# A change to a kernel

A Trainium2 kernel in raw Bass. Each change is traced through the code before it is run; then its result is given, and at the end why.

## The inputs

From the reference program:

~~~python
kernel_name = 'mk_gnn_preln_d2_gnn_r16_6123b6'
~~~

The reference program's inputs, by name, type and shape:

~~~text
x: float32 [3125, 256]
src: int32 [100000]
dst: int32 [100000]
edge_weight: float32 [100000]
L0_gnn_W1: float32 [256, 256]
L0_gnn_b1: float32 [256]
L0_gnn_g1: float32 [256]
L0_gnn_be1: float32 [256]
L0_gnn_W2: float32 [256, 256]
L0_gnn_b2: float32 [256]
L0_gnn_g2: float32 [256]
L0_gnn_be2: float32 [256]
L0_gnn_Wp: float32 [256, 256]
L0_gnn_bp: float32 [256]
L1_gnn_W1: float32 [256, 512]
L1_gnn_attn_l1: float32 [8, 64]
L1_gnn_attn_r1: float32 [8, 64]
L1_gnn_W2: float32 [512, 256]
L1_gnn_attn_l2: float32 [1, 256]
L1_gnn_attn_r2: float32 [1, 256]
~~~

## The kernel

This version passes the check below. Parts that the changes do not touch are left out, as marked.

~~~python
from contextlib import ExitStack
import concourse.bass as bass
from concourse import mybir
F32 = mybir.dt.float32
I32 = mybir.dt.int32
BF16 = mybir.dt.bfloat16
F8 = mybir.dt.float8e4
ALU = mybir.AluOpType
ACT = mybir.ActivationFunctionType
AX = mybir.AxisListType.X
P = 128
N = 3125
NB = 25
NP = NB * P
LAST = N - (NB - 1) * P
E = 100000
CH = 256
NC = 391
EP = NC * CH
# ... lines 20 to 25 stand in the diff
BIG = 1.0e30
EPS = 1e-5
class Eng:
    def __init__(self, sem):
        self.sem, self.n, self.q, self.seen = sem, 0, [], {}
    def need(self, *toks):
        for t in toks:
            if t is None:
                continue
            sem, v = t
            if self.seen.get(id(sem), 0) < v:
                self.seen[id(sem)] = v
                self.q.append(lambda e, sem=sem, v=v: e.wait_ge(sem, v))
    def do(self, f, *toks):
        self.need(*toks)
        self.n += 1
        self.q.append(lambda e: f(e).then_inc(self.sem, 1))
        return self.sem, self.n
# ... lines 44 to 49 left out
class Landing:
    def __init__(self, sem):
        self.sem, self.n = sem, 0
    def go(self, eng, f, *toks):
        eng.need(*toks)
        self.n += 16
        eng.q.append(lambda e: f(e).then_inc(self.sem, 16))
        return self.sem, self.n
def program(nc, x, src, dst, ew, w1, b1, g1, be1, w2, b2, g2, be2, wp, bp,
            gw1, al1, ar1, gw2, al2, ar2, out):
    ctx = ExitStack()
    with ctx:
        def sb(name, shape, dt=F32):
            return ctx.enter_context(nc.sbuf_tensor(name, shape, dt))
        def psum(name, shape):
            return ctx.enter_context(nc.psum_tensor(name, shape, F32))
        def sem(name):
            return ctx.enter_context(nc.semaphore(name))
        def dram(name, shape, dt=F32):
            return nc.dram_tensor(name, shape, dt).ap()
        V, T, A, G, S = (Eng(sem(f"s_{n}")) for n in "vtags")
        lands = {}
        def land(name):
            if name not in lands:
                lands[name] = Landing(sem(f"l_{name}"))
            return lands[name]
        t0 = dram("t0", [NP, D])
        t1 = dram("t1", [NP, D])
        t2 = dram("t2", [NP, 2 * D])
        t3 = dram("t3", [NP, D])
        el_d = dram("el_d", [NP, 8])
        el2_d = dram("el2_d", [NP, 1])
# ... lines 82 to 92 stand in the diff
        a0 = sb("a0", [P, 13000])
        a1 = sb("a1", [P, NB, D])
        xres = sb("xres", [P, NB, D])
# ... lines 96 to 109 stand in the diff
        wps = sb("wps", [P, 2, D])
        gw1s = sb("gw1s", [P, 2, 528])
        gw2s = sb("gw2s", [P, 4, 258])
        vec = sb("vec", [P, 7, D])
        att1 = a0[:, 6400:7424].rearrange("p (i n) -> p i n", i=2)
        att2 = a0[:, 7424:7936].rearrange("p (i n) -> p i n", i=2)
        iota = sb("iota", [P, P])
        iotab = sb("iotab", [P, P], BF16)
        ident = sb("ident", [P, P])
# ... lines 119 to 129 stand in the diff
        exb = sb("exb", [P, 8, 16])
        yt = sb("yt", [P, 2, 512])
        stat = sb("stat", [P, NB, 6])
        mv = sb("mv", [P, NB, 2])
        rstd = sb("rstd", [P, NB])
        nmr = sb("nmr", [P, NB])
        nmu = sb("nmu", [P, NB])
# ... lines 137 to 144 left out
        cin = sb("cin", [P, 2, 8])
        ps = psum("ps", [P, 8 * 512])
        pbig = [ps[:, 1024 * i:1024 * (i + 1)] for i in range(3)]
        tp = [ps[:, 512 * i:512 * (i + 1)] for i in (4, 5)]
        mp = [ps[:, 512 * i:512 * (i + 1)] for i in (6, 7)]
        def bc(ap, shape):
            return ap.to_broadcast(shape)
# ... lines 152 to 158 stand in the diff
        c_id = G.do(lambda e: e.affine_select(out=ident[:, :], in_=ident[:, :], compare_op=ALU.not_equal, fill=1.0, base=0,
                                              pattern=[[-1, P]], channel_multiplier=1), c_z)
        c_on = G.do(lambda e: e.memset(ones[:, :], 1.0))
        c_zu = G.do(lambda e: e.memset(upper[:, :], 0.0))
        c_up = G.do(lambda e: e.affine_select(out=upper[:, :], in_=upper[:, :], compare_op=ALU.is_ge, fill=1.0, base=0,
                                              pattern=[[-1, P]], channel_multiplier=1), c_zu)
        ce = G.do(lambda e: e.memset(ends[:, 0:1], -1))
# ... lines 166 to 172 stand in the diff
            for lo, p0, pn in ((0, 0, P - 1), (EFULL, P - 1, 1)):
                n = J if pn > 1 else E - EFULL
                lt = land(name).go(S, lambda e, lo=lo, p0=p0, pn=pn, n=n: e.dma_start(
                    t[p0:p0 + pn, 0:n], d[lo:lo + pn * n].rearrange("(p n) -> p n", n=n)), dep)
            return lt
# ... lines 178 to 190 stand in the diff
        for t, d in ((w1s, w1), (w2s, w2), (wps, wp)):
            d_wt = land("wt").go(S, lambda e, t=t, d=d: e.dma_start(t[:, :, :], d.rearrange("(k p) n -> p k n", p=P)))
        land("wt").go(S, lambda e: e.dma_start(gw1s[:, :, 0:512], gw1.rearrange("(k p) n -> p k n", p=P)))
        land("wt").go(S, lambda e: e.dma_start(gw2s[:, :, 0:D], gw2.rearrange("(k p) n -> p k n", p=P)))
        for i, d in enumerate((b1, g1, be1, b2, g2, be2, bp)):
            d_wt = land("wt").go(S, lambda e, i=i, d=d: e.dma_start(vec[:, i, :], d.rearrange("(o n) -> o n", o=1).to_broadcast([P, D])))
        for i, d in enumerate((al1, ar1)):
            land("att").go(S, lambda e, i=i, d=d: e.dma_start(
# ... lines 199 to 206 left out
        def scale(b, dep):
# ... lines 208 to 212 left out
            for i in range(NB + max(lag for lag, _ in stages)):
                for lag, f in sorted(stages, key=lambda st: -st[0]):
                    if 0 <= i - lag < NB:
                        f(i - lag)
        GRP = 5
        def store(t, name, b, tok):
            if b % GRP == GRP - 1:
# ... lines 220 to 225 stand in the diff
        def first_norm(b):
# ... lines 227 to 295 stand in the diff
                k = s // P
                e.load(regs["b"], br[k:k + 1, s % P:s % P + 4])
            return e.snap(regs["b"][s % 4], min_val=0, max_val=NB - 1)
        def chunk_of(e, s):
            if s % 4 == 0:
                if "c" not in regs:
                    regs["c"] = [e.alloc_register(f"rc{i}") for i in range(4)]
# ... lines 303 to 346 stand in the diff
                t = None
# ... lines 348 to 383 stand in the diff
        dn = [0]
        tfree, yfree = [None, None], {}
        pfree = [None] * 8
        def bank(i):
            return ps[:, 512 * i:512 * (i + 1)]
        def turn(inp, K, y, slot, dep, shift=0.0):
# ... lines 390 to 397 left out
        def multiply(y, slot, K, ws, Nc, dep, pb, extra=0):
# ... lines 399 to 409 left out
        a1f = a1[:, :, :].rearrange("p b n -> p (b n)")
# ... lines 411 to 446 left out
        sti = a0[:, 10100:10100 + J].bitcast(I32)
        trb = [a0[:, o:o + 448].bitcast(BF16).rearrange("p (g e) -> p g e", e=P) for o in (10900, 12490)]
        M = {}
        jobs = []
        def job(f):
            jobs.append(f)
        def zeros():
            z = V.do(lambda e: e.memset(zer, -BIG), v_reg)
            hz = h_d.rearrange("e h -> (e h)").rearrange("(p n) -> p n", p=P)
            for i in range(4):
                land("hz").go(S, lambda e, i=i: e.dma_start(hz[:, 2 * J * i:2 * J * (i + 1)], zer), z)
            M["hz"] = land("hz").go(S, lambda e: e.dma_start(h2_d.rearrange("e h -> (e h)").rearrange("(p n) -> p n", p=P), zer[:, 0:J]), z)
            land("dp").go(S, lambda e: e.dma_start(dpn, edp_d[0:EP].rearrange("(p n) -> p n", n=J)), d_edp, v_reg)
# ... lines 460 to 469 stand in the diff
            def f():
                v = V.do(lambda e: e.tensor_tensor(ftmp[:, 0:n], g[:, k, 0:n], at[:, i, :], ALU.mult), d_wt, d_att, M.get("f"))
                M["f"] = V.do(lambda e: e.tensor_reduce(g[:, k, c:c + H], ftmp[:, 0:n].rearrange("p (h d) -> p h d", h=H), AX, ALU.add), v)
            return f
        for i in range(2):
            for k in range(2):
                job(fold(gw1s, att1, k, i, 512, 512 + 8 * i, 8))
# ... lines 477 to 479 left out
            def f():
                M["q", id(q)] = V.do(lambda e: e.tensor_tensor(q[:, :], dst_n[:, :], d, ALU.is_equal), M["dp"])
            return f
        def neg(o, q):
            def f():
                M["q", id(o)] = V.do(lambda e: e.tensor_scalar(o[:, :], q[:, :], BIG, -BIG, ALU.mult, ALU.add), M["q", id(q)])
            return f
        def least(i, q):
            def f():
                M["fl"] = V.do(lambda e: e.tensor_reduce(acol[:, i:i + 1], q[:, :], AX, ALU.min), M["q", id(q)])
            return f
        def passing():
# ... lines 492 to 496 left out
            M["pas"] = V.do(lambda e: e.memset(ct[:, 1, P:P + 1], -BIG))
        job(same(negh, dpn))
        job(same(negt, dnn))
        job(neg(negh, negh))
        job(neg(negt, negt))
        for i, q in enumerate((negh, negt)):
            job(least(i, q))
# ... lines 504 to 510 stand in the diff
            def f():
                for g in range(g0, g1):
                    m = min(P, J - P * g)
                    t = T.do(lambda e, g=g, m=m: e.transpose(mp[1][0:m, P * (g - g0):P * (g - g0 + 1)], o[:, P * g:P * g + m], ident[:, :]),
                             M["bits", n], M.get("t"))
                for g in range(g0, g1):
                    m = min(P, J - P * g)
                    v = V.do(lambda e, g=g, m=m: e.tensor_copy(trb[w][0:m, g, :], mp[1][0:m, P * (g - g0):P * (g - g0 + 1)]), t, M.get("p"))
                M["t"] = v
# ... lines 520 to 523 left out
        def rows_out(w, d):
            def f():
                land("tr").go(S, lambda e: e.dma_start(d[0:6 * P, :].rearrange("(g j) e -> j g e", j=P), trb[w][:, 0:6, :]), M["t"])
                M["tr"] = land("tr").go(S, lambda e: e.dma_start(d[6 * P:16 * NG, :], trb[w][0:16 * NG - 6 * P, 6, :]))
            return f
        job(pad)
        for w, (op, n, o, d) in enumerate(((ALU.bitwise_and, 127, slo, trlo_d), (ALU.arith_shift_right, 7, shi, trhi_d))):
            job(source_bits(op, n, o))
# ... lines 532 to 544 stand in the diff
        v_dg = V.do(lambda e: e.tensor_copy(deg[:, :], mp[0][:, 0:NB]), hst["t"])
        pfree[6], pfree[7] = v_dg, M["t"]
        def where_edges_begin():
            T.do(lambda e: e.matmul(mp[0][:, 0:NB], ones[:, :], deg[:, :], start=True, stop=True), v_dg, pfree[6])
            t = T.do(lambda e: e.matmul(mp[1][:, 0:NB], upper[:, :], deg[:, :], start=True, stop=True), c_up, pfree[7])
            v = V.do(lambda e: e.tensor_copy(small[:, 0:NB], mp[0][:, 0:NB]), t)
            v = V.do(lambda e: e.tensor_tensor_scan(small[:, 32:32 + NB], ones[:, 0:NB], small[:, 0:NB], 0.0, ALU.mult, ALU.add), v)
            v = V.do(lambda e: e.tensor_tensor(small[:, 64:64 + NB], small[:, 32:32 + NB], small[:, 0:NB], ALU.subtract), v)
# ... lines 553 to 558 left out
        def conv_stages(tok, ws, ib, last, R, lags):
# ... lines 560 to 563 left out
            def bias(b):
# ... lines 565 to 578 left out
        d_t1 = land("t1").sem, land("t1").n
# ... lines 580 to 583 left out
        def one_hots(s):
# ... lines 585 to 590 left out
            l = land(f"ob{u}").go(S, lambda e: e.dma_start(obb[:, u, 0:16 * P], trlo_d[16 * g:16 * g + 16, :].rearrange("j e -> (j e)").rearrange(
                "(o n) -> o n", o=1).to_broadcast([P, 16 * P])), d_tr, otf["b"][u], v_ob)
            for t in range(4):
                l = land(f"ob{u}").go(S, lambda e, t=t: e.dma_start(
                    obb[25 * t:25 * t + 25, u, 16 * P:GW].rearrange("k (q e) -> k q e", e=P),
                    trhi_d[16 * g + t:16 * g + 16:4, :].rearrange("(o q) e -> o q e", o=1).to_broadcast([25, 4, P])))
            V.do(lambda e: e.tensor_scalar(obo[:, u, 0:16 * P], obb[:, u, 0:16 * P], pidx[:, :], None, ALU.is_equal, saturate=False), l, c_pi, otf["o"][u])
            v = V.do(lambda e: e.tensor_scalar(obo[:, u, 16 * P:GW], obb[:, u, 16 * P:GW], kidx[:, :], None, ALU.not_equal, saturate=False), M["k"])
# ... lines 599 to 605 stand in the diff
        A.need(*otf["o"])
        R = {}
        stage = a3[:, 0:2048].rearrange("p (u n) -> p u n", n=512)
        sfree = [None] * 4
        def turn_w(b):
            R["yw", b] = turn(a1[:, b, :], 2, ysl(2), 2, R["g", b])
        def starts(H, b, er, hd, tok):
            return land(f"sc{H}").go(G, lambda e: e.indirect_dma_start(
# ... lines 614 to 649 left out
        def carry(o, H, ways, dep):
            last = None
# ... lines 652 to 663 left out
            for w in ways:
                last = V.do(lambda e, w=w: e.tensor_copy(cin[:, w, 0:H], mp[w][:, 256:256 + H]), t1_[w])
            return last
        tbl = sb("tbl", [P, 3, 200], BF16)
        def lookup(H, elv, el_sb, groups, dep, more):
            el = el_sb.rearrange("p b h -> p h b")
            W = H * NB
# ... lines 671 to 685 left out
            cnt, t_last = [0], [None]
            def part(g, u, q, m, l):
                b = cnt[0] % 3
                cnt[0] += 1
                pp = pbig[b][:, 0:per * stride].rearrange("p (t w) -> p t w", w=stride)
# ... lines 691 to 711 left out
        def attention(H, eld, elsem, el_sb, hd, exd_flat, d, groups, look):
# ... lines 713 to 723 left out
                def f():
                    K["e", first, h] = sweep(erv, erv, negh, h, -BIG if first else cin[:, 0, h:h + 1])(*([K["l"]] if first else [K["ec"]]))
# ... lines 726 to 728 left out
            def el_sweep(h, c0, c1):
                def f():
                    ini = fv[:, c0 - 1, h:h + 1] if c0 else -BIG
                    K["f", h] = sweep(fv, elv, negh, h, ini, False, c0, c1)(K.get(("f", h)), *K.get("done", (V.n and (V.sem, V.n),)))
# ... lines 733 to 741 left out
            for c0, c1 in zip([0] + cuts[:-1], cuts):
                for h in range(H):
                    later(c1, el_sweep(h, c0, c1))
            toks, t_end = lookup(H, elv, el_sb, groups, look, more)
            while more:
                more.pop(0)[1]()
            g = None
# ... lines 749 to 755 stand in the diff
            halves = ((0, hf), (hf, J * H))
            le = []
            v_er = K["e", False, H - 1]
            G.need(g, *toks)
            for x, y in halves:
                g1_ = G.do(lambda e, x=x, y=y: e.tensor_tensor(flat[3][:, x:y], flat[0][:, x:y], flat[1][:, x:y], ALU.add), v_er, t_end)
                le.append(g1_)
            c0 = cuts[-1] if cuts else 0
# ... lines 764 to 783 left out
            for (x, y), p, q in zip(halves, le, lm):
                v = V.do(lambda e, x=x, y=y: e.tensor_tensor(flat[0][:, x:y], flat[0][:, x:y], flat[1][:, x:y], ALU.subtract), p, q)
                a = A.do(lambda e, x=x, y=y: e.activation(flat[2][:, x:y], flat[0][:, x:y], ACT.Exp), v)
                l = land(f"exs{H}").go(S, lambda e, x=x, y=y: e.dma_start(exd_flat[:, x:y], flat[2][:, x:y]), a)
            return l, a, (g_free,), v
        S.need(c)
        d_ex, a, v_free, v_sub = attention(8, el_d, d_el, elr[:, :, 0:8], h_d,
                            ex_d.rearrange("c p f -> (c p f)").rearrange("(p n) -> p n", p=P), R["sc"], 36, t2_land)
        acc1 = a0[:, :]
# ... lines 793 to 799 stand in the diff
        etmp = a3[:, 0:4096].rearrange("p (u n) -> p u n", n=512)
        v0 = v
        R = {}
        def elu(b):
            u = 2 * (b % 4)
            full = a13[:, b, 0:512]
            blk = full.rearrange("p (h d) -> p h d", h=8)
# ... lines 807 to 811 left out
        def elu2(b):
            u = 2 * (b % 4)
            full = a13[:, b, 0:512]
# ... lines 815 to 817 left out
        def keep2(b):
# ... lines 819 to 821 left out
            pfree[6 + b % 2], pfree[1] = a, R["c"]
            R["sc"] = starts(1, b, elr[:, b, 1:2], h2_d, R["c"])
            store(t3, "t3", b, a)
        pipeline((0, elu), (1, elu2), (2, turn2), (4, product2), (5, keep2))
        c = R["c"]
        d_t3 = land("t3").sem, land("t3").n
        d_el2 = land("el2").go(S, lambda e: e.dma_start(el2_d.rearrange("(b p) h -> p b h", p=P), elr[:, :, 0:1], allow_slow_non_contiguous=True), c)
# ... lines 829 to 840 stand in the diff
        v0 = v
        for b in range(NB):
            v = V.do(lambda e, b=b: e.scalar_tensor_tensor(out=a1[:, b, :], in0=a23[:, b, 0:D], scalar=deg[:, b:b + 1], in1=xres[:, b, :],
                                                           op0=ALU.mult, op1=ALU.add), v0)
            if b < NB - 1 and b % 6 == 5:
                land("out").go(S, lambda e, b=b: e.dma_start(out[(b - 5) * P:(b + 1) * P, :].rearrange("(b p) n -> p b n", p=P),
# ... lines 847 to 869 left out
def kernel(**inputs):
# ... lines 871 to 876 left out
    for name in _INS:
        a = _np.ascontiguousarray(inputs[name])
        arrays[f"in_{name}_dram"] = a
        args.append(nc.dram_tensor(f"in_{name}_dram", a.shape, _mybir.dt.from_np(a.dtype), kind="ExternalInput").ap())
    for i, (shape, dtype) in enumerate(_OUTS):
        dt = _mybir.dt.from_np(_np.dtype(dtype))
        args.append(nc.dram_tensor(f"out_{i}_dram", shape, dt, kind="ExternalOutput").ap())
# ... lines 884 to 887 left out
~~~

## The check

Each version is built for the chip and then run in the instruction-level simulator with its race detector on. The run must end, and the outputs must be finite and agree with the reference within bounds. A version can fail by a data race, a semaphore race, a deadlock, NaN or inf, wrong values, a read of memory that it has not written, or a refusal by the build. The simulator fills memory that was never written with NaN and refuses most reads of bytes that still belong to an earlier tile.

## Change 1, to the kernel above

~~~diff
--- before.py
+++ after.py
@@ -20,6 +20,9 @@
 J = EP // P
 EFULL = (P - 1) * J
 NS = E // CH + NB
+N1 = EP // P
+NS1 = E // P + NB
+SLOT = 264
 NG = (J + 15) // 16
 GW = 20 * P
 D = 256
@@ -82,11 +85,9 @@
         h_d = dram("h_d", [EP, 8])
         h2_d = dram("h2_d", [EP, 1])
         ex_d = dram("ex_d", [NC, P, 16])
-        ex2_d = dram("ex2_d", [NC, P, 2])
-        es_d = dram("es_d", [NC, CH], I32)
-        ed_d = dram("ed_d", [NC, CH], I32)
+        ex2_d = dram("ex2_d", [N1, P])
+        tab_d = dram("tab_d", [N1, 3 * P], I32)
         edp_d = dram("edp_d", [EP + 2], I32)
-        ewt_d = dram("ewt_d", [NC, CH])
         trlo_d = dram("trlo_d", [16 * NG, P], BF16)
         trhi_d = dram("trhi_d", [16 * NG, P], BF16)
         ot_d = dram("ot_d", [P, NG * GW], F8)
@@ -96,14 +97,16 @@
         a3 = sb("a3", [P, 6400])
         src_n = sb("src_n", [P, J], I32)
         dst_n = sb("dst_n", [P, J], I32)
-        w_n = a3[:, 1000:1000 + J]
+        last = sb("last", [1, 3 * P], I32)
         negh = sb("negh", [P, J])
         negt = sb("negt", [P, J])
-        dl = sb("dl", [P, 2, 512])
+        dl1 = sb("dl1", [P, 896])
+        wsl = sb("wsl", [P, 896])
+        src1 = sb("src1", [P, 896], I32)
         ndl = sb("ndl", [P, 2, 512])
-        wsl = sb("wsl", [P, 2, 512])
         srci = sb("srci", [P, 2, 512], I32)
         br = sb("br", [4, P], I32)
+        br1 = sb("br1", [7, P], I32)
         cr = sb("cr", [4, P], I32)
         w1s = sb("w1s", [P, 2, D])
         w2s = sb("w2s", [P, 2, D])
@@ -119,11 +122,11 @@
         ones = sb("ones", [P, P])
         upper = sb("upper", [P, P])
         ioc = sb("ioc", [P, 32])
-        sio = sb("sio", [P, 4])
+        sio = sb("sio", [P, 7])
         pidx = sb("pidx", [P, 1])
         kidx = sb("kidx", [P, 1])
         small = sb("small", [P, 512])
-        smalli = sb("smalli", [P, 64], I32)
+        smalli = sb("smalli", [P, 80], I32)
         ends = sb("ends", [1, 2], I32)
         oh = sb("oh", [P, 4, 2, P])
         oht = sb("oht", [P, 2, P])
@@ -152,7 +155,7 @@
         c_i = G.do(lambda e: e.iota(iota[:, :], [[1, P]], base=0, channel_multiplier=0, allow_small_or_imprecise_dtypes=True))
         c_ib = G.do(lambda e: e.iota(iotab[:, :], [[1, P]], base=0, channel_multiplier=0, allow_small_or_imprecise_dtypes=True))
         c_ic = G.do(lambda e: e.iota(ioc[:, :], [[1, 32]], base=0, channel_multiplier=0, allow_small_or_imprecise_dtypes=True))
-        c_s = G.do(lambda e: e.iota(sio[:, :], [[P, 4]], base=0, channel_multiplier=1, allow_small_or_imprecise_dtypes=True))
+        c_s = G.do(lambda e: e.iota(sio[:, :], [[P, 7]], base=0, channel_multiplier=1, allow_small_or_imprecise_dtypes=True))
         c_pi = G.do(lambda e: e.iota(pidx[:, :], [[1, 1]], base=0, channel_multiplier=1, allow_small_or_imprecise_dtypes=True))
         c_mh = G.do(lambda e: e.memset(mhalf[:, :], -0.5))
         c_z = G.do(lambda e: e.memset(ident[:, :], 0.0))
@@ -166,7 +169,8 @@
         ce = G.do(lambda e: e.memset(ends[:, 1:2], 5000), ce)
         m1 = V.do(lambda e: e.memset(dst_n[:, :], 4000))
         m2 = V.do(lambda e: e.memset(src_n[:, :], 0))
-        m3 = V.do(lambda e: e.memset(w_n, 0.0))
+        V.do(lambda e: e.memset(last[:, :], 0))
+        m3 = V.do(lambda e: e.memset(last[:, P:2 * P], 4000), (V.sem, V.n))
         m4 = V.do(lambda e: e.memset(xres[:, NB - 1, :], 0.0))
         def nat(t, d, name, dep):
             lt = None
@@ -178,13 +182,17 @@
         d_dst = nat(dst_n, dst, "dst", m1)
         half = 12
         d_x = land("x").go(S, lambda e: e.dma_start(xres[:, 0:half, :], x[0:half * P, :].rearrange("(b p) n -> p b n", p=P)))
+        full = E // P
+        for i, d in enumerate((src, dst, ew)):
+            o = tab_d if i < 2 else tab_d.bitcast(F32)
+            land("tab").go(S, lambda e, i=i, d=d, o=o: e.dma_start(o[0:full, P * i:P * (i + 1)], d[0:full * P].rearrange("(c k) -> c k", k=P)))
+            lo_ = last[:, P * i:P * i + E - full * P]
+            lo_ = lo_ if i < 2 else lo_.bitcast(F32)
+            d_last = land("last").go(S, lambda e, d=d, lo_=lo_: e.dma_start(lo_, d[full * P:E].rearrange("(o n) -> o n", o=1)), m3)
+        d_tab = land("tab").go(S, lambda e: e.dma_start(tab_d[full:N1, :], last[:, :]), d_last)
         d_src = nat(src_n, src, "src", m2)
-        d_w = nat(w_n, ew, "w", m3)
         land("x").go(S, lambda e: e.dma_start(xres[:, half:NB - 1, :], x[half * P:(NB - 1) * P, :].rearrange("(b p) n -> p b n", p=P)))
         d_x = land("x").go(S, lambda e: e.dma_start(xres[0:LAST, NB - 1, :], x[(NB - 1) * P:N, :]), m4)
-        d_ed = land("ed").go(S, lambda e: e.dma_start(ed_d.rearrange("c k -> (c k)").rearrange("(p n) -> p n", n=J), dst_n[:, :]), d_dst)
-        d_es = land("es").go(S, lambda e: e.dma_start(es_d.rearrange("c k -> (c k)").rearrange("(p n) -> p n", n=J), src_n[:, :]), d_src)
-        d_ew = land("ewt").go(S, lambda e: e.dma_start(ewt_d.rearrange("c k -> (c k)").rearrange("(p n) -> p n", n=J), w_n), d_w)
         land("edp").go(S, lambda e: e.dma_start(edp_d[1:EP + 1].rearrange("(p n) -> p n", n=J), dst_n[:, :]), d_dst)
         land("edp").go(S, lambda e: e.dma_start(edp_d[0:1].rearrange("(p n) -> p n", n=1), ends[:, 0:1]), ce)
         d_edp = land("edp").go(S, lambda e: e.dma_start(edp_d[EP + 1:EP + 2].rearrange("(p n) -> p n", n=1), ends[:, 1:2]), ce)
@@ -220,6 +228,34 @@
                 return land(name).go(S, lambda e: e.dma_start(
                     t[(b - GRP + 1) * P:(b + 1) * P, :].rearrange("(b p) n -> p b n", p=P), a1[:, b - GRP + 1:b + 1, :]), tok)
             return None
+        cnt = small[:, 0:NB]
+        junk = a3[:, 0:J]
+        c0 = V.do(lambda e: e.memset(cnt, 0.0))
+        for b in range(1, NB):
+            c0 = V.do(lambda e, b=b: e.tensor_scalar(junk, dst_n[:, :], float(P * b), None, ALU.is_lt, ALU.add,
+                                                     accum_out=small[:, b:b + 1]), d_dst, c0)
+        eb = T.do(lambda e: e.matmul(tp[0][:, 0:NB], ones[:, :], cnt, start=True, stop=True), c0, c_on)
+        v_cnt = V.do(lambda e: e.tensor_copy(smalli[:, 0:NB], tp[0][:, 0:NB]), eb)
+        def plan(sh, n, top, o, ci, dep):
+            v = V.do(lambda e: e.tensor_scalar(smalli[:, 32:32 + NB], smalli[:, 0:NB], sh, None, ALU.arith_shift_right), dep)
+            v = V.do(lambda e: e.tensor_copy(small[:, 32:32 + NB], smalli[:, 32:32 + NB]), v)
+            v = V.do(lambda e: e.tensor_tensor(small[:, 64:64 + NB], small[:, 32:32 + NB], ioc[:, 0:NB], ALU.add), v, c_ic)
+            cmp = small[:, 128:128 + 24 * n].rearrange("p (k b) -> p k b", k=n)
+            v = V.do(lambda e: e.tensor_tensor(cmp, bc(sio[:, 0:n].rearrange("p (k o) -> p k o", o=1), [P, n, 24]),
+                                               bc(small[:, 65:65 + 24].rearrange("p (o b) -> p o b", o=1), [P, n, 24]),
+                                               ALU.is_ge), v, c_s)
+            bs, cs, nbs = (small[:, o + 8 * i:o + 8 * i + n] for i in range(3))
+            v = V.do(lambda e: e.tensor_reduce(bs, cmp, AX, ALU.add), v)
+            V.do(lambda e: e.tensor_scalar(nbs, bs, -128.0, None, ALU.mult), v)
+            v = V.do(lambda e: e.tensor_tensor(cs, sio[:, 0:n], bs, ALU.subtract), v)
+            v = V.do(lambda e: e.tensor_scalar(cs, cs, float(top - 1), None, ALU.min), v)
+            return V.do(lambda e: e.tensor_copy(smalli[:, ci:ci + n], cs), v)
+        v_ci = plan(7, 7, N1, 304, 60, v_cnt)
+        rows = a0[:, 0:2688].bitcast(I32).rearrange("p (k w) -> p k w", k=7)
+        for k in range(7):
+            r_in = land("rows").go(G, lambda e, k=k: e.indirect_dma_start(
+                out=rows[:, k, :], out_offset=None, in_=tab_d,
+                in_offset=bass.IndirectOffsetOnAxis(ap=smalli[:, 60 + k:61 + k], axis=0)), d_tab, v_ci)
         K0 = {}
         def first_stats(b):
             K0[b] = scale(b, stats(b, xres[:, b, :], d_x))
@@ -227,69 +263,38 @@
             K0["a"] = norm(b, a1[:, b, :], xres[:, b, :], ACT.Relu, K0[b])
             store(t0, "t0", b, K0["a"])
         pipeline((0, first_stats), (2, first_norm))
-        cnt = small[:, 0:NB]
-        junk = a3[:, 0:J]
-        c0 = V.do(lambda e: e.memset(cnt, 0.0))
-        for b in range(1, NB):
-            c0 = V.do(lambda e, b=b: e.tensor_scalar(junk, dst_n[:, :], float(P * b), None, ALU.is_lt, ALU.add,
-                                                     accum_out=small[:, b:b + 1]), d_dst, c0)
-        eb = T.do(lambda e: e.matmul(tp[0][:, 0:NB], ones[:, :], cnt, start=True, stop=True), c0, c_on)
-        v = V.do(lambda e: e.tensor_copy(smalli[:, 0:NB], tp[0][:, 0:NB]), eb)
-        v = V.do(lambda e: e.tensor_scalar(smalli[:, 32:32 + NB], smalli[:, 0:NB], 8, None, ALU.arith_shift_right), v)
-        v = V.do(lambda e: e.tensor_copy(small[:, 32:32 + NB], smalli[:, 32:32 + NB]), v)
-        v = V.do(lambda e: e.tensor_tensor(small[:, 64:64 + NB], small[:, 32:32 + NB], ioc[:, 0:NB], ALU.add), v, c_ic)
-        cmp = small[:, 128:128 + 96].rearrange("p (k b) -> p k b", k=4)
-        v = V.do(lambda e: e.tensor_tensor(cmp, bc(sio[:, :].rearrange("p (k o) -> p k o", o=1), [P, 4, 24]),
-                                           bc(small[:, 65:65 + 24].rearrange("p (o b) -> p o b", o=1), [P, 4, 24]),
-                                           ALU.is_ge), v, c_s)
-        bs = small[:, 256:260]
-        cs = small[:, 260:264]
-        nbs = small[:, 264:268]
-        v = V.do(lambda e: e.tensor_reduce(bs, cmp, AX, ALU.add), v)
-        V.do(lambda e: e.tensor_scalar(nbs, bs, -128.0, None, ALU.mult), v)
-        v = V.do(lambda e: e.tensor_tensor(cs, sio[:, :], bs, ALU.subtract), v)
-        v = V.do(lambda e: e.tensor_scalar(cs, cs, float(NC - 1), None, ALU.min), v)
-        v_ci = V.do(lambda e: e.tensor_copy(smalli[:, 60:64], cs), v)
-        rows = {}
-        for i, (name, d, dep) in enumerate((("rs", es_d, d_es), ("rd", ed_d, d_ed), ("rw", ewt_d, d_ew))):
-            o = a0[:, 1024 * i:1024 * (i + 1)]
-            o = o.bitcast(I32) if i < 2 else o
-            for k in range(4):
-                rows[name] = land(name).go(G, lambda e, o=o, k=k, d=d: e.indirect_dma_start(
-                    out=o[:, CH * k:CH * (k + 1)], out_offset=None, in_=d,
-                    in_offset=bass.IndirectOffsetOnAxis(ap=smalli[:, 60 + k:61 + k], axis=0)), dep, v_ci)
-        rsf = a0[:, 3072:4096]
-        rdf = a0[:, 4096:5120]
-        v_rs = V.do(lambda e: e.tensor_copy(rsf, a0[:, 0:1024].bitcast(I32)), rows["rs"])
-        v_rd = None
-        for k in range(4):
-            v_rd = V.do(lambda e, k=k: e.tensor_scalar(rdf[:, CH * k:CH * (k + 1)], a0[:, 1024 + CH * k:1024 + CH * (k + 1)].bitcast(I32),
-                                                       small[:, 264 + k:265 + k], None, ALU.add), rows["rd"], v)
-        w = [None, None, None, None]
-        n = 0
+        rsf = a0[:, 2688:3584]
+        rdf = a0[:, 3584:4480]
+        v_rs = V.do(lambda e: e.tensor_copy(rsf.rearrange("p (k w) -> p k w", k=7), rows[:, :, 0:P]), r_in)
+        for k in range(7):
+            v_rd = V.do(lambda e, k=k: e.tensor_scalar(rdf[:, P * k:P * (k + 1)], rows[:, k, P:2 * P], small[:, 320 + k:321 + k], None, ALU.add), v_ci)
         banks = tp + mp
-        tabs = []
-        for f, dep, tab in ((rsf, v_rs, srci), (rdf, v_rd, dl), (a0[:, 2048:3072], rows["rw"], wsl)):
-            for j in range(2):
-                bk = banks[n % 4]
-                for k in range(4):
-                    t = T.do(lambda e, f=f, j=j, k=k, bk=bk: e.transpose(
-                        bk[:, P * k:P * (k + 1)], f[:, CH * k + j:CH * (k + 1):2], ident[:, :]), dep, c_id, w[n % 4], v)
-                w[n % 4] = V.do(lambda e, tab=tab, j=j, bk=bk: e.tensor_copy(tab[:, j, :], bk[:, :]), t)
-                tabs.append(w[n % 4])
-                n += 1
-        v_tab = tabs[-1]
-        v_ndl = V.do(lambda e: e.tensor_scalar(ndl[:, :, :], dl[:, :, :], -1.0, None, ALU.mult), v_tab)
-        for i, (q, tab) in enumerate(((bs, br), (cs, cr))):
-            t = T.do(lambda e, q=q, i=i: e.transpose(banks[i][0:4, 0:P], q, ident[:, :]), v_tab)
-            v_reg = V.do(lambda e, i=i, tab=tab: e.tensor_copy(tab[:, :], banks[i][0:4, 0:P]), t)
+        bank_free = [None] * 4
+        used = [0]
+        rwf = a0[:, 0:2688].rearrange("p (k w) -> p k w", k=7)[:, :, 2 * P:3 * P]
+        parts = ((lambda k: rsf[:, P * k:P * (k + 1)], v_rs, src1), (lambda k: rdf[:, P * k:P * (k + 1)], v_rd, dl1),
+                 (lambda k: rwf[:, k, :], v_rd, wsl))
+        def to_slots(f, dep, tab):
+            for k0, k1 in ((0, 4), (4, 7)):
+                i = used[0] % 4
+                used[0] += 1
+                for k in range(k0, k1):
+                    t = T.do(lambda e, k=k, i=i, k0=k0: e.transpose(banks[i][:, P * (k - k0):P * (k - k0 + 1)], f(k), ident[:, :]), dep, c_id, bank_free[i], v_cnt)
+                bank_free[i] = slot_copy(tab, i, k0, k1, t)
+            return bank_free[i]
+        def slot_copy(tab, i, k0, k1, t):
+            return V.do(lambda e: e.tensor_copy(tab[:, P * k0:P * k1], banks[i][:, 0:P * (k1 - k0)]), t)
+        for f, dep, tab in parts:
+            v_tab = to_slots(f, dep, tab)
+        t = T.do(lambda e: e.transpose(banks[0][0:7, 0:P], small[:, 304:311], ident[:, :]), v_tab)
+        v_reg = V.do(lambda e: e.tensor_copy(br1[:, :], banks[0][0:7, 0:P]), t)
         NR = 6
         ring_free = [None] * 8
         oh_free = [None] * 4
         ps_free = [None] * 3
         ex_free = [None] * 8
         regs = {}
-        def block_of(e, s):
+        def block_of(e, s, br):
             if s % 4 == 0:
                 if "b" not in regs:
                     regs["b"] = [e.alloc_register(f"rb{i}") for i in range(4)]
@@ -303,44 +308,72 @@
                 k = s // P
                 e.load(regs["c"], cr[k:k + 1, s % P:s % P + 4])
             return e.snap(regs["c"][s % 4], min_val=0, max_val=NC - 1)
-        def aggregate(name, table, mode, acc, start, side=None, ahead=None):
-            F = 512 if mode == "heads" else 256
-            W = {"weights": 256, "heads": 520, "one": 257}[mode]
-            nr = NR
-            exd = {"heads": ex_d, "one": ex2_d}.get(mode)
-            ew_ = 16 if mode == "heads" else 2
+        NR1 = 24
+        ring1 = [None] * NR1
+        oh1_free = [None] * 8
+        ps1_free = [None] * 6
+        def aggregate(table, W, acc, start, side=None, ahead=None, weights=None):
+            def gather(s):
+                return land(f"g{s % NR1}").go(G, lambda e: e.indirect_dma_start(
+                    out=a3[:, SLOT * (s % NR1):SLOT * (s % NR1) + D], out_offset=None, in_=table,
+                    in_offset=bass.IndirectOffsetOnAxis(ap=src1[:, s:s + 1], axis=0)), ring1[s % NR1], ahead or start, v_tab)
+            early = [gather(s) for s in range(NR1)] if weights else []
+            ready = weights() if weights else v_tab
+            pend = []
+            done = start
+            for s in range(NS1):
+                r, so = s % NR1, s % 8
+                buf = a3[:, SLOT * r:SLOT * r + W]
+                g_in = early[s] if s < len(early) else gather(s)
+                o = oh[:, so // 2, so % 2, :]
+                ok = V.do(lambda e, s=s, o=o: e.tensor_scalar(o, iota[:, :], dl1[:, s:s + 1], wsl[:, s:s + 1], ALU.is_equal, ALU.mult),
+                          ready, c_i, oh1_free[so])
+                if len(pend) == 4:
+                    done = pend.pop(0)()
+                pp = ps[:, 512 * (s % 6):512 * (s % 6) + W]
+                t = T.do(lambda e, pp=pp, o=o, buf=buf: e.matmul(pp, o, buf, start=True, stop=True), ok, g_in, ps1_free[s % 6])
+                ring1[r] = oh1_free[so] = t
+                def evac(s=s, t=t, pp=pp):
+                    def add(e):
+                        b = block_of(e, s, br1)
+                        d = acc[:, bass.ds(b * W, W)]
+                        return e.tensor_tensor(d, d, pp, ALU.add)
+                    tok = V.do(add, t, done, v_reg)
+                    ps1_free[s % 6] = tok
+                    return tok
+                pend.append(evac)
+                if side is not None and s % 2 == 0:
+                    side(s // 2)
+            for f in pend:
+                done = f()
+            return done
+        def aggregate_heads(table, acc, start, ahead):
+            F, W = 512, 520
             pend = []
             done = start
             for s in range(NS):
-                r = s % nr
+                r = s % NR
                 buf = [a3[:, (2 * r + k) * 512:(2 * r + k) * 512 + F] for k in range(2)]
-                if exd is not None:
-                    q = s % 8
-                    x_in = land(f"ex{q}").go(S, lambda e, s=s, q=q: e.dma_start(
-                        exb[:, q, 0:ew_], exd[bass.ds(chunk_of(e, s), 1), :, :].rearrange("o p f -> (o p) f")), ex_free[q], start, v_reg)
+                q = s % 8
+                x_in = land(f"ex{q}").go(S, lambda e, s=s, q=q: e.dma_start(
+                        exb[:, q, :], ex_d[bass.ds(chunk_of(e, s), 1), :, :].rearrange("o p f -> (o p) f")), ex_free[q], start, v_slots2)
                 for k in range(2):
                     g_in = land(f"g{r}").go(G, lambda e, s=s, k=k, buf=buf: e.indirect_dma_start(
                         out=buf[k], out_offset=None, in_=table,
-                        in_offset=bass.IndirectOffsetOnAxis(ap=srci[:, k, s:s + 1], axis=0)), ring_free[r], ahead or start, v_tab)
+                        in_offset=bass.IndirectOffsetOnAxis(ap=srci[:, k, s:s + 1], axis=0)), ring_free[r], ahead or start, v_slots2)
                 so = s % 4
                 oks = []
                 for k in range(2):
                     o = oh[:, so, k, :]
-                    if mode == "heads":
-                        a = A.do(lambda e, s=s, k=k: e.activation(oht[:, k, :], iota[:, :], ACT.Abs, bias=ndl[:, k, s:s + 1]),
-                                 v_ndl, c_i, oh_free[so])
-                        ok = A.do(lambda e, k=k, o=o: e.activation(o, oht[:, k, :], ACT.Relu, bias=1.0, scale=-1.0), a)
-                    else:
-                        sc = wsl[:, k, s:s + 1] if mode == "weights" else exb[:, s % 8, k:k + 1]
-                        ok = V.do(lambda e, s=s, k=k, o=o, sc=sc: e.tensor_scalar(o, iota[:, :], dl[:, k, s:s + 1], sc, ALU.is_equal, ALU.mult),
-                                  v_tab, c_i, oh_free[so], x_in if exd is not None else None)
+                    a = A.do(lambda e, s=s, k=k: e.activation(oht[:, k, :], iota[:, :], ACT.Abs, bias=ndl[:, k, s:s + 1]),
+                             v_slots2, c_i, oh_free[so])
+                    ok = A.do(lambda e, k=k, o=o: e.activation(o, oht[:, k, :], ACT.Relu, bias=1.0, scale=-1.0), a)
                     oks.append(ok)
-                if mode == "heads":
-                    for k in range(2):
-                        bv = buf[k].rearrange("p (h d) -> p h d", h=8)
-                        mk = V.do(lambda e, k=k, bv=bv, s=s: e.tensor_tensor(
-                            bv, bv, bc(exb[:, s % 8, 8 * k:8 * k + 8].rearrange("p (h o) -> p h o", o=1), [P, 8, 64]), ALU.mult), g_in, x_in)
-                        oks.append(mk)
+                for k in range(2):
+                    bv = buf[k].rearrange("p (h d) -> p h d", h=8)
+                    mk = V.do(lambda e, k=k, bv=bv, s=s: e.tensor_tensor(
+                        bv, bv, bc(exb[:, s % 8, 8 * k:8 * k + 8].rearrange("p (h o) -> p h o", o=1), [P, 8, 64]), ALU.mult), g_in, x_in)
+                    oks.append(mk)
                 if len(pend) == 2:
                     done = pend.pop(0)()
                 pp = pbig[s % 3]
@@ -348,36 +381,22 @@
                 for k in range(2):
                     t = T.do(lambda e, pp=pp, so=so, k=k, buf=buf: e.matmul(pp[:, 0:F], oh[:, so, k, :], buf[k], start=(k == 0), stop=(k == 1)),
                              *oks, g_in, ps_free[s % 3])
-                if mode != "weights":
-                    for k in range(2):
-                        rhs = exb[:, s % 8, 8 * k:8 * k + 8] if mode == "heads" else ones[:, 0:1]
-                        off = 512 if mode == "heads" else 256
-                        t = T.do(lambda e, pp=pp, so=so, k=k, rhs=rhs, off=off: e.matmul(
-                            pp[:, 512:512 + W - off], oh[:, so, k, :], rhs, start=(k == 0), stop=(k == 1)), x_in)
+                for k in range(2):
+                    rhs, off = exb[:, s % 8, 8 * k:8 * k + 8], 512
+                    t = T.do(lambda e, pp=pp, so=so, k=k, rhs=rhs, off=off: e.matmul(
+                        pp[:, 512:512 + W - off], oh[:, so, k, :], rhs, start=(k == 0), stop=(k == 1)), x_in)
                 ring_free[r] = t
                 oh_free[so] = t
-                if exd is not None:
-                    ex_free[s % 8] = t
+                ex_free[s % 8] = t
                 def evac(s=s, t=t, pp=pp):
                     def add(e):
-                        b = block_of(e, s)
+                        b = block_of(e, s, br)
                         d = acc[:, bass.ds(b * W, W)]
-                        if mode == "one":
-                            d = acc[:, bass.ds(b * W, 256)]
-                            return e.tensor_tensor(d, d, pp[:, 0:256], ALU.add)
                         return e.tensor_tensor(d, d, pp[:, 0:W], ALU.add)
-                    tok = V.do(add, t, done, v_reg)
-                    if mode == "one":
-                        def add2(e):
-                            b = e.snap(regs["b"][s % 4], min_val=0, max_val=NB - 1)
-                            d = acc[:, bass.ds(b * W + 256, 1)]
-                            return e.tensor_tensor(d, d, pp[:, 512:513], ALU.add)
-                        tok = V.do(add2)
+                    tok = V.do(add, t, done, v_slots2)
                     ps_free[s % 3] = tok
                     return tok
                 pend.append(evac)
-                if side is not None:
-                    side(s)
             for f in pend:
                 done = f()
             return done
@@ -460,10 +479,10 @@
             M["dp"] = land("dp").go(S, lambda e: e.dma_start(dnn, edp_d[2:EP + 2].rearrange("(p n) -> p n", n=J)), d_edp, v_reg)
         job(zeros)
         def k_index():
-            v = V.do(lambda e: e.tensor_scalar(small[:, 300:303], ioc[:, 1:4], 25.0, None, ALU.mult), c_ic)
-            v = V.do(lambda e: e.tensor_tensor(small[:, 304:307], bc(pidx[:, :], [P, 3]), small[:, 300:303], ALU.is_ge), v, c_pi)
-            v = V.do(lambda e: e.tensor_reduce(small[:, 308:309], small[:, 304:307], AX, ALU.add), v)
-            M["k"] = V.do(lambda e: e.scalar_tensor_tensor(out=kidx[:, :], in0=small[:, 308:309], scalar=-25.0, in1=pidx[:, :],
+            v = V.do(lambda e: e.tensor_scalar(small[:, 480:483], ioc[:, 1:4], 25.0, None, ALU.mult), c_ic)
+            v = V.do(lambda e: e.tensor_tensor(small[:, 484:487], bc(pidx[:, :], [P, 3]), small[:, 480:483], ALU.is_ge), v, c_pi)
+            v = V.do(lambda e: e.tensor_reduce(small[:, 488:489], small[:, 484:487], AX, ALU.add), v)
+            M["k"] = V.do(lambda e: e.scalar_tensor_tensor(out=kidx[:, :], in0=small[:, 488:489], scalar=-25.0, in1=pidx[:, :],
                                                            op0=ALU.mult, op1=ALU.add), v)
         job(k_index)
         def fold(g, at, k, i, n, c, H):
@@ -504,7 +523,7 @@
         job(passing)
         def source_bits(op, n, o):
             def f():
-                v = V.do(lambda e: e.tensor_scalar(sti, src_n[:, :], n, None, op), M.get("b"), M["fl"])
+                v = V.do(lambda e: e.tensor_scalar(sti, src_n[:, :], n, None, op), M.get("b"), M["fl"], d_src)
                 M["b"] = M["bits", n] = V.do(lambda e: e.tensor_copy(o, sti), v)
             return f
         def source_rows(o, n, w, g0, g1):
@@ -532,13 +551,48 @@
             job(source_rows(o, n, w, 0, 4))
             job(source_rows(o, n, w, 4, 7))
             job(rows_out(w, d))
+        rows2 = a0[:, 6400:9472].bitcast(I32).rearrange("p (k u w) -> p k u w", k=4, u=2)
+        rf2 = a0[:, 9472:10496].rearrange("p (k w) -> p k w", k=4)
+        def plan2():
+            M["ci2"] = plan(8, 4, NC, 336, 67, v_cnt)
+            for k in range(4):
+                M["r2"] = land("rows").go(G, lambda e, k=k: e.indirect_dma_start(
+                    out=a0[:, 6400 + 768 * k:7168 + 768 * k].bitcast(I32), out_offset=None, in_=tab_d.rearrange("(c u) w -> c (u w)", u=2),
+                    in_offset=bass.IndirectOffsetOnAxis(ap=smalli[:, 67 + k:68 + k], axis=0)), M["ci2"], M["f"], M["hz"])
+        def slots2(i, tab):
+            def f():
+                if i == 0:
+                    v = V.do(lambda e: e.tensor_copy(rf2.rearrange("p k (u w) -> p k u w", u=2), rows2[:, :, :, 0:P]), M["r2"], M["b"], M["hz"])
+                else:
+                    for k in range(4):
+                        v = V.do(lambda e, k=k: e.tensor_scalar(rf2[:, k, :].rearrange("p (u w) -> p u w", u=2), rows2[:, k, :, P:2 * P],
+                                                                small[:, 352 + k:353 + k], None, ALU.add), M["s2"])
+                for j in range(2):
+                    for k in range(4):
+                        t = T.do(lambda e, k=k, j=j: e.transpose(mp[1][:, P * k:P * (k + 1)], rf2[:, k, j:CH:2], ident[:, :]), v, M["t"])
+                    if i:
+                        M["t"] = V.do(lambda e, j=j: e.tensor_scalar(tab[:, j, :], mp[1][:, :], -1.0, None, ALU.mult), t)
+                    else:
+                        M["t"] = V.do(lambda e, j=j: e.tensor_copy(tab[:, j, :], mp[1][:, :]), t)
+                M["s2"] = M["t"]
+            return f
+        def registers2():
+            for i, tab in enumerate((br, cr)):
+                t = T.do(lambda e, i=i: e.transpose(mp[1][0:4, P * i:P * (i + 1)], small[:, 336 + 8 * i:340 + 8 * i], ident[:, :]), M["t"])
+            for i, tab in enumerate((br, cr)):
+                M["t"] = V.do(lambda e, i=i, tab=tab: e.tensor_copy(tab[:, :], mp[1][0:4, P * i:P * (i + 1)]), t)
+        job(plan2)
+        job(slots2(0, srci))
+        job(slots2(1, ndl))
+        job(registers2)
         def beside(s):
             histogram(s)
             if s % 4 == 2 and jobs:
                 jobs.pop(0)()
         bits()
         d_t0 = land("t0").sem, land("t0").n
-        tok = aggregate("l0", t0, "weights", a1f, d_t0, beside)
+        tok = aggregate(t0, D, a1f, d_t0, beside)
+        v_slots2 = M["t"]
         v_xb, d_hz, v_pas, d_tr = hst["x"], M["hz"], M["pas"], M["tr"]
         S.need(d_hz)
         V.need(d_hz, d_tr)
@@ -599,7 +653,7 @@
             otf["b"][u] = v
             otf["o"][u] = land(f"oo{u}").go(S, lambda e: e.dma_start(ot_d[:, GW * g:GW * (g + 1)], obo[:, u, :]), v)
         T.need(M["f"])
-        tok = aggregate("l1", t1, "weights", a1f, d_t1, one_hots)
+        tok = aggregate(t1, D, a1f, d_t1, one_hots)
         v_sidx = M["sidx"]
         S.need(*otf["o"])
         V.need(*otf["o"])
@@ -749,7 +803,7 @@
             for j in range(16 * groups, J):
                 g = land(f"eg{H}").go(G, lambda e, j=j: e.indirect_dma_start(
                     out=elv[:, j, :], out_offset=None, in_=eld,
-                    in_offset=bass.IndirectOffsetOnAxis(ap=src_n[:, j:j + 1], axis=0)), elsem)
+                    in_offset=bass.IndirectOffsetOnAxis(ap=src_n[:, j:j + 1], axis=0)), elsem, d_src)
             V.need(*toks, g)
             K["done"] = (toks[0],)
             hf = J * H // 2
@@ -793,7 +847,7 @@
         z = V.do(lambda e: e.memset(acc1[:, 6400:], 0.0), v_sub)
         z = V.do(lambda e: e.memset(acc1[:, 0:6400], 0.0), a)
         G.need(*t2_ready, *v_free)
-        tok = aggregate("g1", t2, "heads", acc1, d_ex, ahead=v_free[0])
+        tok = aggregate_heads(t2, acc1, d_ex, v_free[0])
         a13 = acc1.rearrange("p (b w) -> p b w", w=520)
         v = V.do(lambda e: e.tensor_scalar(den[:, :, :], a13[:, :, 512:520], 1e-30, None, ALU.max), tok)
         v = V.do(lambda e: e.reciprocal(den[:, :, :], den[:, :, :]), v)
@@ -829,12 +883,20 @@
         V.need(d_t3, c)
         G.need(c)
         d_ex2, a, v_free, v_sub = attention(1, el2_d, d_el2, elr[:, :, 0:1], h2_d,
-                             ex2_d.rearrange("c p f -> (c p f)").rearrange("(p n) -> p n", p=P), R["sc"], 45, d_t3)
+                             ex2_d.rearrange("c p -> (c p)").rearrange("(p n) -> p n", p=P), R["sc"], 45, d_t3)
         acc2 = a0[:, 0:NB * 257]
         z = V.do(lambda e: e.memset(acc2, 0.0), a)
         S.need(d_t3)
         G.need(d_t3, *v_free)
-        tok = aggregate("g2", t3, "one", acc2, d_ex2, ahead=v_free[0])
+        V.do(lambda e: e.memset(a3[:, 0:SLOT * NR1].rearrange("p (r w) -> p r w", w=SLOT)[:, :, D:D + 1], 1.0), *v_free)
+        xrow = a0[:, 8000:8896].rearrange("p (k w) -> p k w", k=7)
+        def edge_weights():
+            for k in range(7):
+                r_in = land("rows").go(G, lambda e, k=k: e.indirect_dma_start(
+                    out=xrow[:, k, :], out_offset=None, in_=ex2_d,
+                    in_offset=bass.IndirectOffsetOnAxis(ap=smalli[:, 60 + k:61 + k], axis=0)), d_ex2)
+            return to_slots(lambda k: xrow[:, k, :], r_in, wsl)
+        tok = aggregate(t3, D + 1, acc2, z, ahead=v_free[0], weights=edge_weights)
         a23 = acc2.rearrange("p (b w) -> p b w", w=257)
         v = V.do(lambda e: e.tensor_scalar(deg[:, :], a23[:, :, 256], 1e-30, None, ALU.max), tok)
         v = V.do(lambda e: e.reciprocal(deg[:, :], deg[:, :]), v)
~~~

### Trace

1. Hunks in order.
 - Constants: N1=782, NS1=781+25=806, SLOT=264.
 - DRAM: `tab_d` [782,384] replaces three tables; `ex2_d` becomes [782,128].
 - SBUF: `last`, `dl1`, `wsl`, `src1`, `br1` are new or resized; `w_n` and `dl` go; `sio` has 7 columns, `smalli` 80.
 - Loads: semaphores `tab` and `last`; `d_w`, `d_ed`, `d_es`, `d_ew` go.
 - Planning moves ahead of the first norm, as `plan`; gathers go on semaphore `rows`.
 - `to_slots` fills the slot tables through banks 4 to 7.
 - `aggregate` becomes one chunk per slot, 24 ring slots, banks 0 to 5; `aggregate_heads` keeps the old form.
 - `k_index` columns move to 480..488; `d_src` waits are added; jobs `plan2`, `slots2`, `registers2` are added.
 - The last layer uses a ones column and `edge_weights`.

2. Is `tab_d` fully written before it is read? Rows 0..780 come from three DMAs, and row 781 from `last`. E - 781*128 = 32, so each field has 32 real entries and padding 0, 4000, 0. The 4000 memset waits for `(V.sem, V.n)`, evaluated after the first memset was issued. The three `last` loads wait on m3, and the final store waits for `last` at 48, the full sum. `d_tab` is `tab` at 64, also the full sum, so partial completions of several DMAs cannot meet it. Row 781 then holds valid bytes.

3. Does the plan cover every chunk? Block b starts at slot (cnt[b]>>7)+b and ends just before (cnt[b+1]>>7)+b+1. The last slot is 781+24=805, so 806 trips suffice. `sio` of 7 columns reaches 895, and surplus slots are clamped to 781 and never aggregated. The comparison area is small[128:296]; bs, cs, nbs are 304:311, 312:319, 320:327. The second plan has 336:340, 344:348, 352:356. No overlap, and `k_index` has left 304. Each read of a just-written column waits on v; nbs is issued before the returned token.

4. Slot tables. Rows take 7*384=2688 words, rsf ends at 3584, rdf at 4480. The `v_rd` operations name only `v_ci`, but `v_rs` stands before them on the Vector queue and has waited for `r_in` at 112. Both later users of `rows` come after that wait. The weight view reads the third field as fp32, the bits stored through `tab_d.bitcast(F32)`. Groups use bank indices 0,1,2,3,0,1, and each reuse waits on `bank_free[i]`. Bank 4 also held the count product, and every transpose waits for `v_cnt`. Deferred lambdas bind k, i, k0, and f is local to each call. `br1` is a [128,7] transpose to [7,128]; at s=804 the load is row 6, columns 36:40, in range.

5. Does the earlier gather into a0[0:2688] collide with the first norm? The printed calls use xres and a1; the bodies of `stats` and `norm` are left out, so nothing is claimed of them.

6. Aggregate loop. s=0 takes ring 0, one-hot 0, bank 0. At s=4 evac 0 is popped. At s=6 bank 0 waits on `ps1_free[0]`, set at s=4. At s=24 gather waits `ring1[0]`, the matmul of s=0, which waited for that slot's DMA: one DMA in flight per g semaphore. At s=805 ring 13, bank 1. The last ring slot ends at 23*264+257=6329, inside 6400. The accumulate waits on the previous accumulate through `done`. The pending four are drained at the end. A 257-word output fits one 2 KiB bank, as the Trainium skill's PSUM page demands.

7. Banks 1, 3 and 5 are newly used in the weight layers. The printed side jobs use mp[1], the histogram mp[0], banks 7 and 6. For l1 the matmul waits on a gather that followed all t1 stores, so the convolution's PSUM reads are behind it.

8. Side calls fall from 415 to 403 (s//2 for even s up to 804). Pops at 2,6,...,402 number 101. The visible jobs plus the hidden folds are about 35, so all are emptied. The histogram body is left out; if it takes two of the 782 columns per call it needs 391, below 403. The one-hot groups number 49; one per eight calls would need index 384, also below.

9. plan2 and slots2. rows2 covers a0[6400:9472], over att1 and att2. The gathers wait for `M["f"]`, `M["hz"]` and ci2; ci2 comes after every earlier Vector job, which covers Vector reads of dpn and dnn. rf2 9472:10496 overlaps sti from 10100, and slots2(0) waits `M["b"]`. Its second filling waits `M["s2"]`, a copy behind the transposes. `tab_d` seen as [391,768] gives two 128-edge rows per chunk, and j:256:2 restores edge 2w+j, matching ex_d's 8k columns. The queues form no cycle: G waits for Vector work already issued, and Vector needs only that gather. `v_slots2` is read after the loop, the token of registers2, later than all four tables.

10. Heads. Its waits on v_tab and v_ndl became v_slots2, covering srci, ndl, br and cr. `oh_free` starts empty while l1 read oh. Scalar executed the attention Exp behind Vector work that followed all l1 evacuations, so the write of oh cannot pass those matmuls. Register loads happen at s%4==0 in evac order.

11. Last layer. The early 24 gathers wait for v_free and, through `G.need`, d_t3. They write columns 0:256 of each slot; the memset writes column 256 and also waits for v_free. The matmul waits on `ok`, which follows the memset on Vector. ex2_d's flat order is edge order, so row c is edges 128c onward. xrow 8000:8896 lies outside acc2, which ends at 6425, and its gather waits d_ex2, behind the Exp and both exs1 stores. `to_slots` then uses indices 2 and 3, and its transposes wait r_in, hence the whole attention. wsl's overwrite follows the l1 evacuations on Vector, which waited for the matmuls that had waited for the l1 one-hots. `z` orders the first add. The offsets in smalli[60:67] must have survived; printed code writes 0:25, 32:57 and 67:71 only. A write in lines left out cannot be seen.

12. Was src_n's wait lost with d_es? The added `d_src` stands in source_bits and in the tail gathers. dst_n is still awaited by the counting loop.

13. Space: +3*3584 +1536 +512 +76 -8192 = +4684 bytes per partition. The total cannot be formed because declarations are left out; the visible ones come to roughly 202,000 of about 212,990 bytes.

14. Weighing: no printed line gives a fault. The riskiest new access is the rows2 gather over att1 and the scratch; it is closed by the waits on `M["ci2"], M["f"], M["hz"]`. Remaining doubt lies in hidden users of a0, a3, smalli, and in space. The forecast is a pass.

Verdict before the run: it passes the check (chance of passing: 73 in 100).

### Result

The version passed the check.

## Why change 1 passed

A near version failed with a semaphore race:

~~~text
SemaphoreRace: The program ends on core 0 but no engine of the core is ordered after these semaphore increments. Wait for each on core 0 before the program ends (a plain Pool drain also waits for Pool's own DMAs):
  semaphore $109 l_src: SP (I-65) (incremented it to 16), SP (I-66) (incremented it to 32)
~~~

From that version to this one:

~~~diff
--- before.py
+++ after.py
@@ -229,11 +229,4 @@
                     t[(b - GRP + 1) * P:(b + 1) * P, :].rearrange("(b p) n -> p b n", p=P), a1[:, b - GRP + 1:b + 1, :]), tok)
             return None
-        K0 = {}
-        def first_stats(b):
-            K0[b] = scale(b, stats(b, xres[:, b, :], d_x))
-        def first_norm(b):
-            K0["a"] = norm(b, a1[:, b, :], xres[:, b, :], ACT.Relu, K0[b])
-            store(t0, "t0", b, K0["a"])
-        pipeline((0, first_stats), (2, first_norm))
         cnt = small[:, 0:NB]
         junk = a3[:, 0:J]
@@ -264,4 +257,11 @@
                 out=rows[:, k, :], out_offset=None, in_=tab_d,
                 in_offset=bass.IndirectOffsetOnAxis(ap=smalli[:, 60 + k:61 + k], axis=0)), d_tab, v_ci)
+        K0 = {}
+        def first_stats(b):
+            K0[b] = scale(b, stats(b, xres[:, b, :], d_x))
+        def first_norm(b):
+            K0["a"] = norm(b, a1[:, b, :], xres[:, b, :], ACT.Relu, K0[b])
+            store(t0, "t0", b, K0["a"])
+        pipeline((0, first_stats), (2, first_norm))
         rsf = a0[:, 2688:3584]
         rdf = a0[:, 3584:4480]
@@ -524,5 +524,5 @@
         def source_bits(op, n, o):
             def f():
-                v = V.do(lambda e: e.tensor_scalar(sti, src_n[:, :], n, None, op), M.get("b"), M["fl"])
+                v = V.do(lambda e: e.tensor_scalar(sti, src_n[:, :], n, None, op), M.get("b"), M["fl"], d_src)
                 M["b"] = M["bits", n] = V.do(lambda e: e.tensor_copy(o, sti), v)
             return f
@@ -804,5 +804,5 @@
                 g = land(f"eg{H}").go(G, lambda e, j=j: e.indirect_dma_start(
                     out=elv[:, j, :], out_offset=None, in_=eld,
-                    in_offset=bass.IndirectOffsetOnAxis(ap=src_n[:, j:j + 1], axis=0)), elsem)
+                    in_offset=bass.IndirectOffsetOnAxis(ap=src_n[:, j:j + 1], axis=0)), elsem, d_src)
             V.need(*toks, g)
             K["done"] = (toks[0],)
~~~

The easiest thing to lose was the wait on the loads of `src_n`. `nat(src_n, src, "src", m2)` issues two DMAs on one semaphore, reaching 16 and then 32, and `d_src` is the value 32. In the earlier kernel the printed wait on it was in the `d_es` store. Change 1 deletes that store with `es_d`, yet `src_n` is still read by `source_bits` on Vector and by the tail gathers on Pool.

Two added operands keep it right: `M.get("b"), M["fl"], d_src` and `elsem, d_src`. The near version lacks exactly these. Its message says that no engine is ordered after `l_src` going to 16 and to 32, which are those two loads. It reports the unwaited increments at program end. The code adds that both readers of `src_n` then had no wait on `l_src`; no run shows a race on `src_n` by name. The other difference, moving the first norm behind the plan, adds no wait on `d_src`.

The deciding rule comes from the message: each increment by a DMA needs an engine ordered after it before the program ends. The Trainium skill's DMA page supplies the data side: only the full count means that all data landed.

On a chip. No chip run of this version is shown, and a pass in the simulator leaves that open.

The trace in hindsight. Step 12 decided it: it asked whether `src_n`'s wait was lost with `d_es` and found both added `d_src` operands. It considered the reads only, not the end-of-program rule. Recounts agree: 806 slots, 403 side calls, 101 pops, slot end 6329, `acc2` end 6425, growth of 4684 bytes.

Step 5 rested on the left-out bodies of `stats` and `norm`. Step 8 guessed at the histogram and one-hot rates, step 11 at hidden writes to `smalli`, and step 13 at undeclared space. The pass settles these for the build and the simulator only.

To carry over. When a change deletes a DMA that held the wait on an earlier load, find every remaining reader of the loaded tile and check that each is ordered after the load's full count. Check also that some engine is ordered after those increments before the program ends.
